# A change to a kernel

A Trainium2 kernel in raw Bass. Each change is traced through the code before it is run; then its result is given, and at the end why.

## The inputs

From the reference program:

~~~python
kernel_name = 'mk_adj_ffn_d1_adj_r2_1f863c'
_drawn_inputs = setup_inputs
def setup_inputs(seed: int=0):
    np.random.seed(seed)
    _w = jnp.asarray
    def _rec_inputs():
        import jax
        import jax.numpy as jnp
        _gk = jax.random.key(seed)
        x = -0.0002928 + 1 * jax.random.normal(jax.random.fold_in(_gk, 1), (32, 256, 256), jnp.float32)
        _a = jax.random.bernoulli(jax.random.fold_in(_gk, 2), 0.0625, (256, 256))
        adj = _a.astype(jnp.int32)
        return (x, adj)
    x, adj = _rec_inputs()
    def _L0_gnn_setup():
        import jax, jax.numpy as jnp
        import numpy as np
        D_MODEL = 256
        NUM_HEADS = 8
        D_HEAD = D_MODEL // NUM_HEADS
        B, N = (4, 1024)
        key = jax.random.key(seed)
        ks = jax.random.split(key, 10)
        s = 1.0 / np.sqrt(D_MODEL)
        inp = {'h': jax.random.normal(ks[0], (B, N, D_MODEL), dtype=jnp.float32), 'adj': jax.random.randint(ks[1], (N, N), 0, 2, dtype=jnp.int32), 'Wq': jax.random.uniform(ks[2], (D_MODEL, D_MODEL), jnp.float32, -s, s), 'bq': jax.random.uniform(ks[3], (D_MODEL,), jnp.float32, -s, s), 'Wk': jax.random.uniform(ks[4], (D_MODEL, D_MODEL), jnp.float32, -s, s), 'bk': jax.random.uniform(ks[5], (D_MODEL,), jnp.float32, -s, s), 'Wv': jax.random.uniform(ks[6], (D_MODEL, D_MODEL), jnp.float32, -s, s), 'bv': jax.random.uniform(ks[7], (D_MODEL,), jnp.float32, -s, s), 'Wo': jax.random.uniform(ks[8], (D_MODEL, D_MODEL), jnp.float32, -s, s), 'bo': jax.random.uniform(ks[9], (D_MODEL,), jnp.float32, -s, s)}
        return inp
    _L0_gnn_all = _L0_gnn_setup()
    _L0_gnn_in = {k: v for k, v in _L0_gnn_all.items() if k in ('Wq', 'bq', 'Wk', 'bk', 'Wv', 'bv', 'Wo', 'bo')}
    del _L0_gnn_all
    def _L0_ffn_setup():
        import jax, jax.numpy as jnp
        import numpy as np
        NEXPERTS = 16
        key = jax.random.key(seed)
        k1, k2, k3, k4 = jax.random.split(key, 4)
        B, S, D = (4, 1024, 256)
        E, Sets, F = (16, 4, 32)
        scale = 0.02
        return {'x': jax.random.normal(k1, (B, S, D), dtype=jnp.float32), 'controller': jax.random.normal(k2, (D, E, Sets), dtype=jnp.float32) * scale, 'f1': jax.random.normal(k3, (D, E, Sets, F), dtype=jnp.float32) * scale, 'f2': jax.random.normal(k4, (E, Sets, F, D), dtype=jnp.float32) * scale}
    _L0_ffn_all = _L0_ffn_setup()
    _L0_ffn_in = {k: v for k, v in _L0_ffn_all.items() if k in ('controller', 'f1', 'f2')}
    del _L0_ffn_all
    return {'x': x, 'adj': adj, 'L0_gnn_Wq': _L0_gnn_in['Wq'], 'L0_gnn_bq': _L0_gnn_in['bq'], 'L0_gnn_Wk': _L0_gnn_in['Wk'], 'L0_gnn_bk': _L0_gnn_in['bk'], 'L0_gnn_Wv': _L0_gnn_in['Wv'], 'L0_gnn_bv': _L0_gnn_in['bv'], 'L0_gnn_Wo': _L0_gnn_in['Wo'], 'L0_gnn_bo': _L0_gnn_in['bo'], 'L0_ffn_controller': _L0_ffn_in['controller'], 'L0_ffn_f1': _L0_ffn_in['f1'], 'L0_ffn_f2': _L0_ffn_in['f2']}
def setup_inputs(seed=0):
    import zlib
    import numpy as np
    out = dict(_drawn_inputs(seed))
    spreads = {}
    factors = {'L0_gnn_bq': 28.886, 'L0_gnn_bk': 64.0, 'L0_gnn_bv': 2.804}
    for name, (base, spread) in spreads.items():
        noise = np.random.default_rng([zlib.crc32(name.encode()), seed]).standard_normal(out[name].shape)
        drawn = base * np.exp(spread * noise) if base else spread * noise
        out[name] = jnp.asarray(drawn.astype(out[name].dtype))
    for name, factor in factors.items():
        out[name] = (out[name] * factor).astype(out[name].dtype)
    return out
~~~

## The kernel

This version passes the check below. Parts that the changes do not touch are left out, as marked.

~~~python
from contextlib import ExitStack
import numpy as np
import concourse.bass as bass
from concourse import mybir
F32 = mybir.dt.float32
F32R = mybir.dt.float32r
BF16 = mybir.dt.bfloat16
I32 = mybir.dt.int32
ALU = mybir.AluOpType
ACT = mybir.ActivationFunctionType
AX = mybir.AxisListType
P = 128
# ... lines 13 to 17 left out
def gnn_moe_kernel(nc, x, adj, Wq, bq, Wk, bk, Wv, bv, Wo, bo, controller, f1, f2, out):
    B, N, D = x.shape
    DH = D // HEADS
    KT = D // P
    QT = N // P
# ... lines 23 to 26 left out
    TILES = B * N // P
    ES = controller.shape[1] * controller.shape[2]
    F = f1.shape[3]
    CT = 16
    CHUNKS = TILES // CT
    UT = 4
    UNITS = CT // UT
    GPT = P // T
    CG = CT * GPT
    CP = CG // 2
    QUADS = ES // 4
    SLOTS = 5
    QUARTERS = P // 32
    NORMS = 4
    REGIONS = 7
    AHEAD = 2
    INNERS = 8
    PAIRS_OF_BANKS = 3
    assert D == 2 * P and N == 2 * P and DH == 32 and ES == 64 and F == 32 and CG == P and B % 4 == 0
# ... lines 46 to 50 left out
    def by_expert(c, tile, tiles, half):
        first = c * CG + GPT * tile
        return scratch[half, first:first + GPT * tiles, :].rearrange("(c two) (e d) -> (two e) c d", two=2, d=D)
# ... lines 54 to 57 left out
    with ExitStack() as ctx:
        def sb(name, shape, dt=F32):
            return ctx.enter_context(nc.sbuf_tensor(name, shape, dt))
        def sem(name):
            return ctx.enter_context(nc.semaphore(name))
        X1 = sb("X1", [P, TILES, D])
        f1s = sb("f1s", [P, KT, ES, F])
        f2s = sb("f2s", [P, QUADS, D])
        ctl = sb("ctl", [P, KT, ES])
# ... lines 67 to 72 left out
        mv2 = sb("mv2", [P, TILES, 2])
        root = sb("root", [P, 4, 2 * QT])
        roots = sb("roots", [P, 4, TILES])
        gmax = sb("gmax", [P, UT * GPT // 2])
# ... lines 77 to 96 left out
        WT = place("WT", [P, 4, KT, D])
        Vs = place("Vs", [P, 2, QT, D])
        hT = place("hT", [P, KT, N])
# ... lines 100 to 112 left out
        XS = place("XS", [P, KT, ES, CG])
        stage = place("stage", [P, SLOTS, 4, D])
        h2, permT = [None] * NORMS, [None] * REGIONS
        h2[3] = place("h2_3", [P, UT, D])
        for r in (6, 2, 5, 4, 3):
            permT[r] = place(f"permT{r}", [P, UT * P])
        assert at[0] >= attention_end
        for i in range(3):
            h2[i] = place(f"h2_{i}", [P, UT, D])
        for r in range(2):
            permT[r] = place(f"permT{r}", [P, UT * P])
        h2T = place("h2T", [P, KT, UT * P])
        inner = h2T[:, :, :].rearrange("p k (b g) -> p (k b) g", g=CG)
        permR = place("permR", [P, 2, UT * P])
        LT = place("LT", [P, UT * P // 2])
        XRlast = nc.alloc_sbuf_tensor_at("XRlast", [P, CT, 4, D], F32, offset=floor)
        XR = stage
        assert max(at[0], attention_end) <= nc.sbuf_usable_end
        banks = ctx.enter_context(nc.psum_tensor("bank", [P, 8, 512], F32))
        bank = [banks[:, i, :] for i in range(8)]
        S = bank[0:3]
        PTb = bank[4:6]
        Ob = bank[6]
        M = (bank[7], bank[3])
# ... lines 137 to 139 left out
        early_root, late_root = sem("early_root"), sem("late_root")
# ... lines 141 to 153 left out
        last_in = [sem(f"last_in{i}") for i in range(CT // 2)]
# ... lines 155 to 175 left out
        log_ready, perm_done = sem("log_ready"), sem("perm_done")
        pbt_ready = sem("pbt_ready")
        perm_saved = sem("perm_saved")
        sel_low, sel_ready = sem("sel_low"), sem("sel_ready")
        sel_dve, sel_act = sem("sel_dve"), sem("sel_act")
        in_ready = sem("in_ready")
        in_dve, in_act = sem("in_dve"), sem("in_act")
        f2_ready = sem("f2_ready")
        st_dve, st_act = sem("st_dve"), sem("st_act")
        moved = [sem(f"moved{i}") for i in range(SLOTS)]
        gathered = [sem(f"gathered{i}") for i in range(SLOTS)]
        sc_ready = sem("sc_ready")
        fin_done = sem("fin_done")
        out_done = sem("out_done")
        block = ctx.enter_context(nc.Block())
        def in_loop(n):
            return not isinstance(n, int)
        def batches(eng, body):
            body(0, 0, False)
            body(1, 1, False)
            with eng.Fori(1, B // 2 - 2) as i:
                for par in range(2):
                    body(i * 2 + par, par, False)
            for b in range(B - 4, B):
                body(b, b % 2, b == B - 1)
        def xbatch(v, b):
            return v[:, b * QT:b * QT + QT, :] if isinstance(b, int) else v[:, bass.ds(b * QT, QT), :]
        def xtile(i):
            return X1[:, i, :] if isinstance(i, int) else X1[:, bass.ds(i, 1), :].rearrange("p o d -> p (o d)")
        def prev(b):
            return b - 1
        def head(slot):
            return slot % 2 * HPG + slot // 2
        def sum_of(h, t):
            g, j = divmod(h, HPG)
            return sums[:, g, t, j:j + 1]
        def slot_of(h):
            g, j = divmod(h, HPG)
            return 2 * j + g
        def stack_landed(b, par, j):
            if isinstance(b, int) and b == 0 and j == 2:
                return first_stack, 64
            apart = 64 if par == 0 and j == 2 else 0
            return stacked[par][j], (64 * (b // 2 + 1) if isinstance(b, int) else (b - par) * 32 + 64) - apart
        def s_bank(n):
            return S[n % 3]
# ... lines 222 to 228 stand in the diff
            return bank[(7, 0, 1, 2)[s % 4]]
        def scatters(u):
            return ((), (0, 1), (2, 3, 4), (5, 6, 7))[u]
        def region(n):
            return n % REGIONS
        def chosen(tile, j):
            return permT[region(tile // UT)][:, (tile % UT * 4 + j) * 32:(tile % UT * 4 + j) * 32 + 32]
        def first_bank(q, hf):
            return 4 + 2 * ((2 * q + hf) % PAIRS_OF_BANKS) if (2 * q + hf) % PAIRS_OF_BANKS < 2 else 2
        def products(q, hf):
            b = first_bank(q, hf)
            return stage[:, q % SLOTS, 2 * hf:2 * hf + 2, :], banks[:, b:b + 2, 0:D]
        def stack_rows(par, j, r):
            chosen = (slice(0, 3, 2), slice(0, 4, 3), slice(1, 3, 1), slice(1, 4, 2))[r]
            src = parts[32 * j:32 * j + 32, par, :, :, :].rearrange("p s g n -> p s (g n)")
            return stack[32 * r:32 * r + 32, par, j, :, :].bitcast(F32), src[:, chosen, :].bitcast(F32)
        def uses_of_slot(s):
            return (QUADS - s + SLOTS - 1) // SLOTS
        def tile_slot(tile):
            return (tile + 1) % SLOTS
        def arrived(c, tile):
            first = (tile_slot(tile) - 1) % SLOTS
            per = (CT - first + SLOTS - 1) // SLOTS
            return (c * per + (tile - first) // SLOTS + 1) * 32
        def landed(c, i):
            return (c * uses_of_slot(i % SLOTS) + i // SLOTS + 1) * 16
        def relu_half(q):
            return QUADS // 2, q // 2
        @block.sync
        def _(sp):
            def load_x(b, par):
                if in_loop(b) or (b - par) * 8 > 0:
                    sp.wait_ge(x_in[par], (b - par) * 8)
                sp.dma_start(xbatch(X1, b), xbatch(xt, b)).then_inc(x_in[par], 16)
            def stack_parts(b, par):
                sp.wait_ge(q_saved, b + 1)
                sp.wait_ge(k_saved, b + 1)
                for j in range(HPG):
                    for r in range(4):
# ... lines 268 to 282 left out
            with sp.Fori(1, B // 2 - 2) as i:
# ... lines 284 to 288 left out
            sp.dma_start(LT[:, 0:KT * ES].rearrange("p (k e) -> p k e", k=KT), controller.rearrange("(t p) e s -> p t (e s)", p=P)).then_inc(ctl_in, 16)
            for b in range(B - 4, B):
# ... lines 291 to 295 left out
            spread_rows(B - 1)
            def move(c, q):
                n = c * QUADS + q
                sp.wait_ge(st_dve, n + 1)
                sp.wait_ge(st_act, n + 1)
                sp.dma_start(by_group(c, q), stage[:, q % SLOTS, :, :].rearrange("p j d -> p (j d)"))\
                    .then_inc(moved[q % SLOTS], 16)
            def gather(c, tile, half):
                if tile >= SLOTS and half == 0:
                    sp.wait_ge(sc_ready, c * (CT // 2) + (tile - SLOTS) // 2 + 1)
# ... lines 306 to 312 left out
            def store(c, s):
                n = c * (CT // 2) + s
                sp.wait_ge(fin_done, n + 1)
                tiles = slice(2 * n, 2 * n + 2)
                sp.dma_start(ot[:, tiles, :], X1[:, tiles, :]).then_inc(out_done, 16)
            EARLY = 3
            for c in range(CHUNKS):
                for q in range(QUADS):
                    move(c, q)
                for q in range(QUADS // 2 - SLOTS, QUADS // 2):
                    written(c, q)
                for i in range(EARLY):
                    if c < CHUNKS - 1:
                        written(c, QUADS - SLOTS + i)
# ... lines 327 to 329 left out
                for q in range(QUADS - SLOTS, QUADS):
# ... lines 331 to 333 left out
                for tile in range(CT):
# ... lines 335 to 337 left out
                for s in range(CT // 2):
                    store(c, s)
            for i in range(CT // 2):
# ... lines 341 to 343 left out
            for s in range(CT // 2):
                store(CHUNKS - 1, s)
            sp.wait_ge(out_done, CHUNKS * (CT // 2) * 16)
        @block.gpsimd
        def _(pool):
# ... lines 349 to 357 left out
            for j, value in enumerate((-0.5, 1.5, -1.0)):
                nc.gpsimd.memset(newton[:, j, :], value).then_inc(newton_set, 1)
            pool.wait_ge(q_saved, 1)
            pool.wait_ge(k_saved, 1)
            for r in range(4):
                nc.gpsimd.dma_start(*stack_rows(0, 2, r)).then_inc(first_stack, 16)
            pool.wait_ge(bias_done, 1)
            pool.wait_ge(newton_set, 3)
            def spread_reciprocals(b):
                pool.wait_ge(rsum_done, b + 1)
                if in_loop(b) or b > 0:
                    pool.wait_ge(turn_done, b)
                every = [P, G * QT * HPG, 32 // HPG]
                nc.gpsimd.tensor_tensor(spread[:, 0, :].rearrange("p (s d) -> p s d", d=32 // HPG),
                                        rsum[:, :, :, :].rearrange("p g t h -> p (g t h)").unsqueeze(2).broadcast_to(every),
                                        nans[:, :, :, :].rearrange("p g t h -> p (g t h)").unsqueeze(2).broadcast_to(every),
                                        ALU.mult).then_inc(spread_done, 1)
            def add_bo(b, par, last):
                pool.wait_ge(ln_done, b + 1)
                xb = xbatch(X1, b)
                nc.gpsimd.tensor_tensor(xb, xb, bob[:, :, :], ALU.add).then_inc(bo_added, 1)
            def refine(b):
                X, Y, A, C = (root[:, j, :] for j in range(4))
                marks = [0]
                def link(ins):
                    marks[0] += 1
                    ins.then_inc(pool_chain, 1)
                    pool.wait_ge(pool_chain, (b - 1) * 7 + marks[0])
                minus_half, three_halves, minus_one = (newton[:, j, :] for j in range(3))
                pool.wait_ge(guess_done, b + 1)
                link(nc.gpsimd.tensor_tensor(X, X, minus_half, ALU.mult))
                for i in range(3):
                    link(nc.gpsimd.tensor_tensor(A, Y, Y, ALU.mult))
                    link(nc.gpsimd.tensor_tensor(C, A, X, ALU.mult))
                    link(nc.gpsimd.tensor_tensor(C, C, three_halves, ALU.add))
                    link(nc.gpsimd.tensor_tensor(Y, Y, C, ALU.mult))
                link(nc.gpsimd.tensor_tensor(A, mv[:, :, 0], Y, ALU.mult))
                nc.gpsimd.tensor_tensor(shift[:, :], A, minus_one, ALU.mult).then_inc(root_done, 2)
            def clear(r):
# ... lines 397 to 403 stand in the diff
                    tile = n * UT + t
                    last = nc.gpsimd.tensor_scalar(h2[n % NORMS][:, t, :], xtile(tile), mv2[:, tile, 0:1],
                                                   roots[:, 1, tile:tile + 1], ALU.subtract, ALU.mult)
                last.then_inc(h2_done, 1)
            def batch(b, par, last):
                if in_loop(b) or b > 0:
                    spread_reciprocals(prev(b))
                if par == 1 and (in_loop(b) or b + 4 < B):
                    refine(b)
                add_bo(b, par, last)
                if isinstance(b, int) and b == B - 2:
                    pool.wait_ge(ctl_in, 16)
                    nc.gpsimd.tensor_copy(ctl[:, :, :].rearrange("p k (e half) -> p k half e", half=2),
                                          LT[:, 0:KT * ES].rearrange("p (k half e) -> p k half e", k=KT, half=2))\
                        .then_inc(ctl_done, 1)
                    pool.wait_ge(early_root, 1)
                    norm_unit(0)
                    norm_unit(1)
                if last:
                    norm_unit(2)
            batches(pool, batch)
            spread_reciprocals(B - 1)
            pool.wait_ge(hT_ready, B)
            clear(2)
            pool.wait_ge(max_done, B * 8)
            clear(3)
            pool.wait_ge(bo_added, B)
            clear(4)
            pool.wait_ge(rbc_in, 16 * QUARTERS * B)
            norm_unit(3)
            pool.wait_ge(wo_ready, B)
            clear(5)
            pool.wait_ge(onorm_done, B)
            clear(6)
            for n in range(4, CHUNKS * UNITS):
                norm_unit(n)
        @block.tensor
        def _(pe):
            pe.wait_ge(consts, 2)
            def keep_busy(times):
                for _ in range(times):
                    nc.tensor.matmul(bank[5][:, 0:P], ident[:, :], ident[:, :], start=True, stop=True)
            keep_busy(16)
            def weight_transpose(w):
                pe.wait_ge(w_in[w], 16)
                for ob in range(KT):
                    for ib in range(KT):
# ... lines 451 to 453 left out
            def bias_product():
                pe.wait_ge(setup_dve, 1)
                for k in range(KT):
                    last = nc.tensor.matmul(bank[4][:, 0:D], bvx[:, k, :], WT[:, 3, k, :], start=(k == 0), stop=(k == KT - 1))
                last.then_inc(bias_ready, 1)
            def h_transpose(b, into=M[0]):
# ... lines 460 to 462 left out
                for t in range(QT):
                    for k in range(KT):
# ... lines 465 to 467 left out
            def project(w, m, ready):
                for g in range(G):
                    for k in range(KT):
                        last = nc.tensor.matmul(m[:, g * N:g * N + N], WT[:, w, k, g * P:g * P + P], hT[:, k, :],
                                                start=(k == 0), stop=(k == KT - 1))
# ... lines 473 to 485 left out
            def v_project(b):
                pe.wait_ge(k_saved, b + 1)
                for t in range(QT):
                    for k in range(KT):
                        last = nc.tensor.matmul(M[0][:, t * D:t * D + D], hT[:, k, t * P:t * P + P], WT[:, 2, k, :],
                                                start=(k == 0), stop=(k == KT - 1))
# ... lines 492 to 538 left out
            def unit_transpose(n, ks=(bank[0], bank[1])):
                pe.wait_ge(h2_done, n + 1)
                for k in range(KT):
                    for t in range(UT):
                        last = nc.tensor.transpose(ks[k][:, t * P:t * P + P],
                                                   h2[n % NORMS][:, t, k * P:k * P + P], ident[:, :])
                last.then_inc(h2T_ready, 1)
            def logits(n, into=bank[2]):
# ... lines 547 to 549 left out
                for k in range(KT):
                    for half in range(2):
                        r = slice(64 * half, 64 * half + 64)
                        own = h2T[:, k, :].rearrange("p (c two t) -> p c two t", two=2, t=T)[:, :, half, :]
                        last = nc.tensor.matmul(into[r, 0:UT * P // 2], ctl[:, k, :], own,
                                                start=(k == 0), stop=(k == KT - 1))
                last.then_inc(log_ready, 1)
            def one_hot_transpose(n, into=bank[2]):
                pe.wait_ge(perm_done, n + 1)
                for t in range(UT):
# ... lines 560 to 577 left out
            def batch(b, par, last):
                first = isinstance(b, int) and b == 0
                late = isinstance(b, int) and b >= B - 2
# ... lines 581 to 591 left out
                    unit_transpose(0, (M[0], M[1]))
                if not last:
                    q_project(b + 1)
                if not first:
                    pv(prev(b), 1 - par, 0)
                    pv(prev(b), 1 - par, 1)
                scores(b, par, 2)
                scores(b, par, 3)
                scores(b, par, 4)
                p_transpose(b, 0)
                p_transpose(b, 1)
                if last:
                    pe.wait_ge(ctl_done, 1)
                    logits(0, M[0])
                if not last:
                    v_project(b + 1)
                scores(b, par, 5)
                scores(b, par, 6)
                scores(b, par, 7)
                p_transpose(b, 2)
                p_transpose(b, 3)
                if last:
                    one_hot_transpose(0, M[0])
                if not late:
                    h_transpose(b + 2)
                if not first:
                    o_project(prev(b), last)
                p_transpose(b, 4)
                p_transpose(b, 5)
                if last:
                    pe.wait_ge(perm_saved, 1)
                    pe.wait_ge(res_done, b)
                    unit_transpose(1, (M[0], M[1]))
            batches(pe, batch)
            p_transpose(B - 1, 6)
            p_transpose(B - 1, 7)
            logits(1, M[0])
            pv(B - 1, 1, 0)
            pv(B - 1, 1, 1)
# ... lines 631 to 652 stand in the diff
                    pe.wait_ge((in_act, in_dve)[q % 2], c * per + before + 1)
                for k in range(KT):
                    for j in range(4):
                        last = nc.tensor.matmul(bank[q % 2][32 * j:32 * j + 32, 0:CG],
                                                f1s[:, k, 4 * q + j, :], XS[:, k, row_of(4 * q + j), :],
                                                start=(k == 0), stop=(k == KT - 1))
                last.then_inc(in_ready, 1)
            def contract(c, q):
                n = c * QUADS + q
                per, before = relu_half(q)
                pe.wait_ge((in_act, in_dve)[q % 2], c * per + before + 1)
                if q == 1:
                    if c > 0:
                        pe.wait_ge(fin_done, c * (CT // 2))
                    following = min((c + 1) * UNITS, CHUNKS * UNITS - 1)
                    pe.wait_ge(perm_saved, following + 1)
                    pe.wait_ge(perm_done, min(following + AHEAD, CHUNKS * UNITS))
                for hf in range(2):
                    if 2 * q + hf >= PAIRS_OF_BANKS:
                        pe.wait_ge((st_act, st_dve)[hf], n - 1 + hf)
                    for j in (2 * hf, 2 * hf + 1):
                        r = slice(32 * j, 32 * j + 32)
                        last = nc.tensor.matmul(bank[first_bank(q, hf) + j % 2][:, 0:D], inner[r, q % INNERS, :],
                                                f2s[r, q, :], start=True, stop=True)
                    last.then_inc(f2_ready, 1)
            def scatter_last(s):
                pe.wait_ge(last_in[s], 32)
                if s > 3:
                    pe.wait_ge(fin_done, (CHUNKS - 1) * (CT // 2) + s - 3)
                for tt in range(2):
                    for j in range(4):
                        tile = (CHUNKS - 1) * CT + 2 * s + tt
                        last = nc.tensor.matmul(out_bank(s)[32 * j:32 * j + 32, tt * D:tt * D + D],
                                                chosen(tile, j), XRlast[:, 2 * s + tt, j, :],
                                                start=True, stop=True)
                last.then_inc(sc_ready, 1)
            def scatter(c, s):
                n = c * (CT // 2) + s
                if s > 0:
                    pe.wait_ge(fin_done, n)
                for tt in range(2):
                    tile = 2 * s + tt
                    pe.wait_ge(gathered[tile_slot(tile)], arrived(c, tile))
                    for j in range(4):
                        last = nc.tensor.matmul(bank[3][32 * j:32 * j + 32, tt * D:tt * D + D],
                                                chosen(c * CT + tile, j), XR[:, tile_slot(tile), j, :],
                                                start=True, stop=True)
                last.then_inc(sc_ready, 1)
            def unit(c, u):
                n = c * UNITS + u
                ahead = n + AHEAD < CHUNKS * UNITS
# ... lines 704 to 726 stand in the diff
                for q in range(QUADS):
                    if q + 1 < QUADS:
                        expand(c, q + 1)
                    contract(c, q)
            for c in range(CHUNKS):
                for u in range(UNITS):
                    unit(c, u)
                experts(c)
            for s in range(CT // 2):
                scatter_last(s)
                if s + 1 < CT // 2:
                    for _ in range(3):
                        nc.tensor.matmul(bank[5][:, 0:P], ident[:, :], ident[:, :], start=True, stop=True)
        @block.scalar
        def _(act):
            for w, W in enumerate((Wq, Wk)):
                act.dma_start(wtmp[:, 2 * w:2 * w + 2, :], W.rearrange("(t p) i -> p t i", p=P)).then_inc(w_in[w], 16)
            for t, b in ((bqs, bq), (bks, bk), (bvs, bv)):
                act.dma_start(t[:, :], b.rearrange("(g p) -> p g", p=P), allow_slow_non_contiguous=True).then_inc(b_in, 16)
            for w, W in ((2, Wv), (3, Wo)):
                act.dma_start(wtmp[:, 2 * w:2 * w + 2, :], W.rearrange("(t p) i -> p t i", p=P)).then_inc(w_in[w], 16)
            act.dma_start(bob[:, :, :], bo.partition_broadcast(P).unsqueeze(1).broadcast_to([P, 2, D])).then_inc(bo_in, 16)
            def save_weight(w):
                act.wait_ge(wt_ready, w + 1)
                nc.scalar.mul(WT[:, w, :, :], weight_bank(w)[:, :], -SCALE if w == 0 else 1.0).then_inc(wt_saved, 1)
            def save_h2T(n, ks=(bank[0], bank[1])):
                act.wait_ge(h2T_ready, n + 1)
                for k in range(KT):
                    last = nc.scalar.copy(h2T[:, k, :], ks[k][:, :])
                last.then_inc(h2T_saved, 1)
            def save_one_hot(n, src=bank[2]):
                act.wait_ge(pbt_ready, n + 1)
                nc.scalar.copy(permR[:, n % 2, :], src[:, :]).then_inc(perm_saved, 1)
            def save_hT(b, src=M[0]):
                act.wait_ge(hT_ready, b + 1)
                nc.scalar.copy(hT[:, :, :], src[:, :]).then_inc(hT_saved, 1)
            def apply_norm(b, par):
                c = QT * par
                act.wait_ge(root_done, b + 1)
# ... lines 766 to 771 left out
            def save_v(b, par):
# ... lines 773 to 775 left out
                nc.scalar.copy(Vs[:, par, :, :], M[0][:, :].rearrange("p (t d) -> p t d", t=QT)).then_inc(v_saved, 1)
# ... lines 777 to 801 left out
            def save_pt(b, h):
# ... lines 803 to 805 left out
                nc.scalar.copy(PTs[:, h, :], PTb[h % 2][:, :]).then_inc(pt_act, 1)
# ... lines 807 to 815 left out
            save_q(0, 0)
            save_k(0, 0)
            apply_norm(1, 1)
            act.wait_ge(q_saved, 1)
            act.wait_ge(k_saved, 1)
            for r in (2, 3):
                act.dma_start(*stack_rows(0, 0, r)).then_inc(stacked[0][0], 16)
            save_v(0, 0)
            save_hT(1, Ob)
            def batch(b, par, last):
                first = isinstance(b, int) and b == 0
                late = isinstance(b, int) and b >= B - 2
                if not last:
                    save_k(b + 1, 1 - par)
                if not first:
                    save_pt(prev(b), 7)
                if not late:
                    apply_norm(b + 2, par)
                exps(b, 0)
                if last:
                    save_h2T(0, (M[0], M[1]))
                if not last:
                    save_q(b + 1, 1 - par)
                exps(b, 1)
                exps(b, 2)
                save_pt(b, 1)
                exps(b, 3)
                if not last:
                    save_v(b + 1, 1 - par)
                exps(b, 4)
                exps(b, 5)
                if not late:
                    save_hT(b + 2)
                save_pt(b, 3)
                if last:
                    save_one_hot(0, M[0])
                exps(b, 6)
                exps(b, 7)
                save_pt(b, 5)
                if last:
# ... lines 856 to 875 stand in the diff
                    if q >= INNERS:
                        act.wait_ge(f2_ready, (c * QUADS + q - INNERS) * 2 + 2)
                    nc.scalar.activation(inner[:, q % INNERS, :], bank[q % 2][:, 0:CG], ACT.Relu).then_inc(in_act, 1)
                save_inner(0)
                for q in range(QUADS):
                    if q + 1 < QUADS and (q + 1) % 2 == 0:
                        save_inner(q + 1)
                    act.wait_ge(f2_ready, (c * QUADS + q) * 2 + 2)
                    s = q % SLOTS
                    if landed(c, q) > 16:
                        act.wait_ge(moved[s], landed(c, q) - 16)
                    nc.scalar.copy(*products(q, 1)).then_inc(st_act, 1)
            for c in range(CHUNKS):
                for u in range(UNITS):
                    unit(c, u)
                experts(c)
        @block.vector
        def _(dve):
            chain = [0, 0]
            def link(ins):
                chain[1] += 1
                ins.then_inc(dve_chain, 1)
                dve.wait_ge(dve_chain, chain[0] + chain[1])
            def mark(ins):
                chain[1] += 1
                ins.then_inc(dve_chain, 1)
            def chain_wait():
                dve.wait_ge(dve_chain, chain[0] + chain[1])
            def root_step(i, variance, buffer):
                X, Y, A, C = (buffer[:, j, :] for j in range(4))
                if i == 0:
                    return nc.vector.tensor_scalar(X, variance, EPS, None, ALU.add)
                if i == 1:
                    return nc.vector.tensor_scalar(Y.bitcast(I32), X.bitcast(I32), -0.5, float(0x5f3759df),
                                                   ALU.mult, ALU.add)
                if i % 3 == 2:
                    return nc.vector.scalar_tensor_tensor(A, Y, -0.5, Y, ALU.mult, ALU.mult)
                if i % 3 == 0:
                    return nc.vector.tensor_tensor(C, A, X, ALU.mult)
                return nc.vector.scalar_tensor_tensor(Y, C, 1.5, Y, ALU.add, ALU.mult)
            ROOT_STEPS = 11
            def roots_step(i, tiles, done):
                chain_wait()
                ins = root_step(i, mv2[:, tiles, 1], roots[:, :, tiles])
                if i == ROOT_STEPS - 1:
                    ins.then_inc(done, 1)
                else:
                    mark(ins)
# ... lines 924 to 943 left out
            def first_step(i, b):
                own = slice(b * QT, b * QT + QT)
                chain_wait()
                if i < ROOT_STEPS:
# ... lines 948 to 951 left out
            def step(i, b, guess=None):
# ... lines 953 to 958 left out
                elif i < ROOT_STEPS:
# ... lines 960 to 1020 left out
            def keep_statistics(b):
                chain_wait()
                tiles = slice(b * QT, b * QT + QT) if isinstance(b, int) else bass.ds(b * QT, QT)
                nc.vector.tensor_copy(mv2[:, tiles, :], mvr[:, :, :])
            def tied_logits(n, src=bank[2]):
                dve.wait_ge(log_ready, n + 1)
                mark(nc.vector.tensor_tensor(LT[:, :].rearrange("p (g t) -> p g t", t=T),
                                             src[:, 0:UT * P // 2].rearrange("p (g t) -> p g t", t=T),
                                             tie[:, :, :].broadcast_to([P, UT * GPT // 2, T]), ALU.add))
            def group_maximum():
                chain_wait()
                mark(nc.vector.tensor_reduce(gmax[:, :], LT[:, :].rearrange("p (g t) -> p g t", t=T), AX.X, ALU.max))
            def one_hot(n):
# ... lines 1034 to 1036 left out
                if n >= REGIONS:
                    dve.wait_ge(sc_ready, (n - REGIONS + 1) * (CT // 2) // UNITS)
                for half in range(2):
                    r = slice(64 * half, 64 * half + 64)
                    own = permT[region(n)][r, :].rearrange("p (c two t) -> p c two t", two=2, t=T)[:, :, half, :]
                    last = nc.vector.tensor_tensor(own, LT[r, :].rearrange("p (g t) -> p g t", t=T),
                                                   gmax[r, :].unsqueeze(2).broadcast_to([64, UT * 4, T]), ALU.is_equal)
                last.then_inc(perm_done, 1)
            for b in range(2):
                first_sums(b)
                for i in range(ROOT_STEPS + 1):
# ... lines 1048 to 1060 left out
            nc.vector.tensor_copy(bvx, bvs[:, :].unsqueeze(2).broadcast_to([P, KT, P])).then_inc(setup_dve, 1)
            sums_of(2)
            mean_variance(mv, 2 * QT)
            for i in range(ROOT_STEPS + 1):
# ... lines 1065 to 1067 left out
            nc.vector.tensor_tensor(bob[:, :, :], bob[:, :, :],
                                    bank[4][:, 0:D].unsqueeze(1).broadcast_to([P, 2, D]), ALU.add).then_inc(bias_done, 1)
# ... lines 1070 to 1074 left out
            def batch(b, par, last):
                first = isinstance(b, int) and b == 0
                ahead = par == 1 and (in_loop(b) or b + 4 < B)
                def norm_step(i):
                    if ahead:
                        if i < 2:
                            step(i, b + 3, guess_done)
                    elif isinstance(b, int) and b == B - 3 and i < ROOT_STEPS:
                        roots_step(i, slice(0, (B - 4) * QT), early_root)
                if isinstance(b, int) and b > B - 4:
# ... lines 1085 to 1092 left out
                if ahead:
# ... lines 1094 to 1106 left out
                if last:
                    tied_logits(0, M[0])
                save_pt(b, 0)
                if last:
                    group_maximum()
                norm_step(0)
                maximum(b, 5, lambda: norm_step(1))
                if last:
                    one_hot(0)
                if not first:
                    normalise(prev(b))
                norm_step(2)
                save_pt(b, 2)
                norm_step(3)
                maximum(b, 6, lambda: norm_step(4))
                norm_step(5)
                maximum(b, 7, lambda: norm_step(6))
                if not first:
                    residual(prev(b))
                norm_step(7)
                save_pt(b, 4)
                norm_step(8)
                if not first:
                    sums_of_result(prev(b), lambda: norm_step(9))
                    mean_variance(mvr, QT)
                norm_step(10)
                if not first:
                    keep_statistics(prev(b))
                reciprocals(b, lambda: norm_step(11))
            batches(dve, batch)
            chain[0], chain[1] = chain[0] + chain[1], 0
            turn(B - 1)
            save_pt(B - 1, 6)
            tied_logits(1, M[0])
            group_maximum()
            normalise(B - 1)
            one_hot(1)
            residual(B - 1)
            sums_of_result(B - 1)
# ... lines 1146 to 1157 stand in the diff
                xb = X1[:, 2 * n:2 * n + 2, :]
                product = out_bank(s) if c == CHUNKS - 1 else bank[3]
                nc.vector.tensor_tensor(xb, xb, product[:, :].rearrange("p (t d) -> p t d", t=2), ALU.add)\
                    .then_inc(fin_done, 1)
            def unit(c, u):
                n = c * UNITS + u
                ahead = n + AHEAD < CHUNKS * UNITS
                pairs = scatters(u) if c > 0 else ()
                save_selected(c, u, 0)
# ... lines 1167 to 1188 stand in the diff
                    if q >= INNERS:
                        dve.wait_ge(f2_ready, (c * QUADS + q - INNERS) * 2 + 2)
                    nc.vector.tensor_scalar(inner[:, q % INNERS, :], bank[q % 2][:, 0:CG], 0.0, None, ALU.max)\
                        .then_inc(in_dve, 1)
                for q in range(QUADS):
                    if q + 1 < QUADS and (q + 1) % 2 == 1:
                        save_inner(q + 1)
                    dve.wait_ge(f2_ready, (c * QUADS + q) * 2 + 1)
                    s = q % SLOTS
                    if landed(c, q) > 16:
                        dve.wait_ge(moved[s], landed(c, q) - 16)
                    nc.vector.tensor_copy(*products(q, 0)).then_inc(st_dve, 1)
            for c in range(CHUNKS):
                for u in range(UNITS):
                    unit(c, u)
                experts(c)
            for s in range(CT // 2):
                finish(CHUNKS - 1, s)
    return nc
_INS = ['x', 'adj', 'L0_gnn_Wq', 'L0_gnn_bq', 'L0_gnn_Wk', 'L0_gnn_bk', 'L0_gnn_Wv', 'L0_gnn_bv', 'L0_gnn_Wo',
        'L0_gnn_bo', 'L0_ffn_controller', 'L0_ffn_f1', 'L0_ffn_f2']
def kernel(**inputs):
    import concourse.bacc as _bacc
    from concourse.bass_utils import run_bass_kernel_spmd as _run
    nc = _bacc.Bacc("TRN2", target_bir_lowering=False, num_devices=1, dynamic_dma_scratch_size=1024)
    arrays, args = {}, []
    for name in _INS:
        a = np.ascontiguousarray(inputs[name])
        arrays[f"in_{name}"] = a
        args.append(nc.dram_tensor(f"in_{name}", a.shape, mybir.dt.from_np(a.dtype), kind="ExternalInput").ap())
    shape = inputs['x'].shape
    args.append(nc.dram_tensor("out_0", shape, F32, kind="ExternalOutput").ap())
    gnn_moe_kernel(nc, *args)
    r = _run(nc, [arrays], core_ids=[0])
    return r.results[0]["out_0"]
~~~

## The check

Each version is built for the chip and then run in the instruction-level simulator with its race detector on. The run must end, and the outputs must be finite and agree with the reference within bounds. A version can fail by a data race, a semaphore race, a deadlock, NaN or inf, wrong values, a read of memory that it has not written, or a refusal by the build. The simulator fills memory that was never written with NaN and refuses most reads of bytes that still belong to an earlier tile.

## Change 1, to the kernel above

~~~diff
--- before.py
+++ after.py
@@ -222,7 +222,7 @@
         def copy_selected(copy, tile, hf):
             first = GPT * tile + 4 * hf
             return copy(XS[:, :, :, first:first + 4].rearrange("p k e (j two) -> p k e j two", two=2),
-                        banks[:, 4 + 2 * hf:6 + 2 * hf, 0:2 * P].rearrange("p j (k two e) -> p k e j two", k=KT, two=2))
+                        banks[:, 4 + 2 * hf:6 + 2 * hf, tile % 2 * 2 * P:tile % 2 * 2 * P + 2 * P].rearrange("p j (k two e) -> p k e j two", k=KT, two=2))
         def weight_bank(w):
             return bank[(0, 1, 2, 6)[w]]
         def out_bank(s):
@@ -397,7 +397,7 @@
                 nc.gpsimd.memset(permT[r][:, :], 0.0).then_inc(zeroed, 1)
             def norm_unit(n):
                 if n >= NORMS:
-                    pool.wait_ge(sel_ready, (n - NORMS + 1) * UT)
+                    pool.wait_ge(sel_ready, (n - NORMS + 1) * (UT // 2))
                 if n == CHUNKS * UNITS - UNITS // 2:
                     pool.wait_ge(late_root, 1)
                 for t in range(UT):
@@ -631,22 +631,23 @@
             o_project(B - 1, True)
             pe.wait_ge(onorm_done, B)
             pe.wait_ge(perm_done, AHEAD)
-            def select(n, t):
-                tile = n * UT + t
-                if t == 0:
+            def select(n, h):
+                i = n * (UT // 2) + h
+                if h == 0:
                     pe.wait_ge(perm_saved, n + 1)
-                if t == 0 and n > 0 and n % UNITS == 0:
-                    pe.wait_ge(st_dve, n // UNITS * QUADS)
-                    pe.wait_ge(st_act, n // UNITS * QUADS)
-                for hf in range(2):
-                    if tile > 0:
-                        pe.wait_ge((sel_dve, sel_act)[hf], tile)
-                    for k in range(KT):
-                        for j in (2 * hf, 2 * hf + 1):
-                            r = slice(32 * j, 32 * j + 32)
-                            last = nc.tensor.matmul(bank[4 + j][:, k * P:k * P + P], h2[n % NORMS][r, t, k * P:k * P + P],
-                                                    permR[r, n % 2, t * P:t * P + P], start=True, stop=True)
-                    last.then_inc((sel_low, sel_ready)[hf], 1)
+                if i > 0:
+                    pe.wait_ge(sel_dve, i)
+                    pe.wait_ge(sel_act, i)
+                for t in (2 * h, 2 * h + 1):
+                    for hf in range(2):
+                        for k in range(KT):
+                            for j in (2 * hf, 2 * hf + 1):
+                                r = slice(32 * j, 32 * j + 32)
+                                c = t % 2 * 2 * P + k * P
+                                last = nc.tensor.matmul(bank[4 + j][:, c:c + P], h2[n % NORMS][r, t, k * P:k * P + P],
+                                                        permR[r, n % 2, t * P:t * P + P], start=True, stop=True)
+                        if t % 2 == 1:
+                            last.then_inc((sel_low, sel_ready)[hf], 1)
             def expand(c, q):
                 if q > 1:
                     per, before = relu_half(q - 2)
@@ -704,23 +705,22 @@
                 pairs = scatters(u) if c > 0 else ()
                 if ahead:
                     unit_transpose(n + AHEAD)
-                select(n, 0)
+                if u == 0 and c > 0:
+                    pe.wait_ge(st_dve, c * QUADS)
+                    pe.wait_ge(st_act, c * QUADS)
                 if n + 1 < CHUNKS * UNITS:
                     one_hot_transpose(n + 1)
+                select(n, 0)
                 if pairs:
                     scatter(c - 1, pairs[0])
-                select(n, 1)
                 if ahead:
                     logits(n + AHEAD)
-                select(n, 2)
-                if pairs:
-                    scatter(c - 1, pairs[1])
-                select(n, 3)
-                if len(pairs) > 2:
-                    scatter(c - 1, pairs[2])
+                select(n, 1)
+                for s in pairs[1:]:
+                    scatter(c - 1, s)
             def experts(c):
-                pe.wait_ge(sel_dve, (c + 1) * CT)
-                pe.wait_ge(sel_act, (c + 1) * CT)
+                pe.wait_ge(sel_dve, (c + 1) * (CT // 2))
+                pe.wait_ge(sel_act, (c + 1) * (CT // 2))
                 if c == 0:
                     pe.wait_ge(ffn_in, 16 * 2)
                 expand(c, 0)
@@ -856,20 +856,21 @@
                     save_h2T(1, (M[0], M[1]))
             batches(act, batch)
             save_pt(B - 1, 7)
-            def save_selected(c, u, t):
-                act.wait_ge(sel_ready, c * CT + u * UT + t + 1)
-                copy_selected(nc.scalar.copy, u * UT + t, 1).then_inc(sel_act, 1)
+            def save_selected(c, u, h):
+                i = (c * UNITS + u) * (UT // 2) + h
+                act.wait_ge(sel_ready, i + 1)
+                for t in (2 * h, 2 * h + 1):
+                    last = copy_selected(nc.scalar.copy, u * UT + t, 1)
+                last.then_inc(sel_act, 1)
             def unit(c, u):
                 n = c * UNITS + u
                 ahead = n + AHEAD < CHUNKS * UNITS
                 if ahead:
                     save_h2T(n + AHEAD)
-                save_selected(c, u, 0)
                 if n + 1 < CHUNKS * UNITS:
                     save_one_hot(n + 1)
+                save_selected(c, u, 0)
                 save_selected(c, u, 1)
-                save_selected(c, u, 2)
-                save_selected(c, u, 3)
             def experts(c):
                 def save_inner(q):
                     act.wait_ge(in_ready, c * QUADS + q + 1)
@@ -1146,12 +1147,15 @@
             mean_variance(mvr, QT)
             keep_statistics(B - 1)
             mark(nc.vector.memset(newt[:, :], 0.0))
-            def save_selected(c, u, t):
-                dve.wait_ge(sel_low, c * CT + u * UT + t + 1)
-                copy_selected(nc.vector.tensor_copy, u * UT + t, 0).then_inc(sel_dve, 1)
-            def late_root_steps(c, u, t):
-                if c == 0 and u * UT + t < ROOT_STEPS:
-                    roots_step(u * UT + t, slice((B - 4) * QT, TILES), late_root)
+            def save_selected(c, u, h):
+                i = (c * UNITS + u) * (UT // 2) + h
+                dve.wait_ge(sel_low, i + 1)
+                for t in (2 * h, 2 * h + 1):
+                    last = copy_selected(nc.vector.tensor_copy, u * UT + t, 0)
+                last.then_inc(sel_dve, 1)
+            def late_root_steps(c, u, i):
+                if c == 0 and 3 * u + i < ROOT_STEPS:
+                    roots_step(3 * u + i, slice((B - 4) * QT, TILES), late_root)
             def finish(c, s):
                 n = c * (CT // 2) + s
                 dve.wait_ge(sc_ready, n + 1)
@@ -1167,22 +1171,17 @@
                 late_root_steps(c, u, 0)
                 if pairs:
                     finish(c - 1, pairs[0])
-                save_selected(c, u, 1)
+                if ahead:
+                    tied_logits(n + AHEAD)
                 late_root_steps(c, u, 1)
                 if ahead:
-                    tied_logits(n + AHEAD)
-                save_selected(c, u, 2)
+                    group_maximum()
                 late_root_steps(c, u, 2)
-                if pairs:
-                    finish(c - 1, pairs[1])
-                if ahead:
-                    group_maximum()
-                save_selected(c, u, 3)
-                late_root_steps(c, u, 3)
                 if ahead:
                     one_hot(n + AHEAD)
-                if len(pairs) > 2:
-                    finish(c - 1, pairs[2])
+                save_selected(c, u, 1)
+                for s in pairs[1:]:
+                    finish(c - 1, s)
             def experts(c):
                 def save_inner(q):
                     dve.wait_ge(in_ready, c * QUADS + q + 1)
~~~

### Trace

1. Hunks in order.
- `copy_selected`: the PSUM read in banks 4-7 moves to columns `tile % 2 * 2 * P`, 256 wide.
- `norm_unit`: the `sel_ready` threshold becomes `(n-3)*2`.
- PE `select(n, h)`: two tiles per call. It waits on both `sel_dve` and `sel_act` at `i`, and increments `sel_low`/`sel_ready` once per pair. The `st_*` waits leave it.
- PE `unit`: the `st_*` waits stand after `unit_transpose`, `one_hot_transpose(n+1)` precedes `select(n,0)`, and two scatters go to the end. `experts` waits for `(c+1)*8`.
- ACT: `save_selected(c,u,h)` makes two copies, and `save_one_hot(n+1)` goes first.
- DVE: pair-wise `save_selected`, late root steps indexed `3*u+i`, and `tied_logits`, `group_maximum`, `one_hot` before `save_selected(c,u,1)`, with finishes after it.

2. Shapes. CG = 16*GPT = 128 gives GPT = 8 and T = 16. TILES = 64, CHUNKS = 4, UNITS = 4, QUADS = 16. For t=0 the columns are `c` = 0 and 128; for t=1, 256 and 384, ending at 512. One bank is 2 KiB, or 512 fp32, so the pair fills it exactly. The copy reads 0:256 for even tiles and 256:512 for odd ones, and `u*UT+t` has the parity of t. The order (k two e) matches k*P, so the values fit.

3. Does `start=True` on t=1 spoil t=0 in the same bank? The Trainium skill's PSUM page says that `first_mm` clears written bits over the bank and quadrants, not data. Each product is one matmul with K=32 rows and nothing accumulates on it later. Row tile j writes only bank 4+j, so two row tiles never share a bank. This is clean.

4. Can a reader meet a writer in banks 4-7? `sel_low` comes after t odd, hf=0, when banks 4 and 5 are finished; the remaining hf=1 matmuls write 6 and 7. MATMULs complete in program order, so the one increment covers t=0 too. The next call waits `sel_dve >= i` and `sel_act >= i`. Values: select(0,0) has i=0, select(0,1) i=1, select(5,1) i=11, select(15,1) i=31. The savers wait i+1 and increment once after their second copy, on strict FIFO engines. At the end of chunk 3, `experts` waits 32, which is 16 units times 2. Contract q=0 can then write 4-7.

5. h2 reuse. `norm_unit(4)` waits for sel_ready 2, which is unit 0 complete; `norm_unit(15)` waits 24, units 0..11, where 11 is the last user of slot 3. `sel_ready` is the last increment of the pair, so hf=0 reads are also finished.

6. Moved `st_*` waits. `one_hot_transpose` writes bank 2, which contract products also use. At c>0, u=0 the waits `c*QUADS` stand before it, then before select. `unit_transpose(n+2)` writes banks 0 and 1; those belong to expand, and contract waited for `in_act`/`in_dve` on them. It preceded the old `st_*` waits as well.

7. Is bank 2 safe between one-hot and logits inside a unit? `one_hot_transpose(n+1)` waits perm_done n+2, so DVE has read logits(n+1) out of bank 2. Then logits(n+2) needs `save_one_hot(n+1)` finished. The head of `logits` is left out, but the diff keeps the order one_hot_transpose(n+1), then logits(n+2). In addition select(n,1), after logits, would prove it too late, so the proof rests on the unprinted wait. The old code likewise had only select(n,0) and select(n,1) around it: select(n,1) waited sel_act for tile 4n, which ACT copied before `save_one_hot(n+1)`, so it gave no such order. No ordering for this pair is removed.

8. permR. `save_one_hot(n+1)` overwrites slot (n+1)%2, last read by select(n-1). It waits for pbt_ready n+2, from a transpose issued after those matmuls, and PE completes matmuls in order. At n=0, one_hot_transpose(1) now comes before select(0,0). Its bank 2 was a score bank, and select(0,0) waited only perm_saved 1, already waited in the last batch. So no order is lost.

9. Does the reorder close a cycle in a plain unit? PE: unit_transpose(n+2), one_hot_transpose(n+1) (perm_done n+2, given in DVE unit n-1), select(n,0), scatter, logits, select(n,1). ACT: save_h2T, save_one_hot(n+1), fed before select, then the two copies. DVE: save_selected 0, finish, tied_logits (fed by logits, before select(n,1)), one_hot, save_selected 1. Select(n,1) needs only the h=0 copies. Nothing points backward.

10. The sharper question is `one_hot(n)` waiting for `(n-6)*2` scatters, now before the later finishes.
- Unit 5: one_hot(7) needs sc_ready 2. Scatter 0 gives 1; scatter 1 follows select(5,1) and needs fin_done 1, and finish 0 already precedes one_hot on DVE. Reached.
- Unit 6: one_hot(8) needs 4. It starts at 2; scatter 2 gives 3, finish 2 gives fin_done 3, scatter 3 gives 4. Scatter 4 needs finish 3, which is after one_hot but is not needed by it.
- Unit 7: one_hot(9) needs 6. It starts at 5 and scatter 5 gives 6.
- Unit 8: needs 8, all done. Units 9, 10, 11 need 10, 12, 14 from 8, 10, 13, the same pattern. Unit 13: needs 18 from 16, as unit 5.

Gathers for scatter 3 use tiles 6 and 7, with sc_ready waits of c*8+1 and c*8+2, both already met. The chain is live in every unit, with unit 6 having exactly no slack.

11. The scatters and bank 3. Each waits `fin_done >= n` for s>0, with finishes in the same order on DVE. For c>0, contract q=1 waits fin_done c*8, reached by unit u=3's finishes 5, 6, 7. Its perm_saved 4c+5 and perm_done 4c+6 come from ACT and DVE unit 4c+3.

12. Late roots. `3*u+i` runs 0..11, the guard stops at 10, so all 11 steps run in order once; step 10 at u=3, i=1 increments `late_root`. `norm_unit(14)` waits on it and reads tiles 56..63. Each step has its chain_wait. Pool needs it first for unit_transpose(14) in unit 12. No cycle.

13. LT and gmax. tied_logits(n+2) overwrites LT after one_hot(n+1), whose completion PE awaited before issuing logits(n+2). group_maximum chain-waits. `one_hot` now follows it with no copy between when c>0; its first lines are left out. A copy is no semaphore wait, so the old code needed one there as well.

14. XS. Copies of chunk c wait on selects that follow all expand(c-1) matmuls. Hidden users of the halved semaphores, if any, cannot be checked; the printed ones all match.

15. Weighing. The riskiest new arrangement is `one_hot(n+AHEAD)` ahead of `save_selected(c, u, 1)` and the later finishes. It is closed by PE's select(n,1) needing only the h=0 copies and by `finish(c - 1, pairs[0])` standing earlier. The double-width bank use closes on both engines' waits at `i`. The remaining doubt is in unprinted waits. The forecast is a pass.

Verdict before the run: it passes the check (chance of passing: 88 in 100).

### Result

The version passed the check. It also gave the right result on a Trainium2 chip.

## Why change 1 passed

A near version failed with a data race:

~~~text
PsumBankConflict: PSUM bank conflict (core 0): PE WRITE(bank) and the earlier Activation READ(bank) both use PSUM bank 2, partitions 0-31, and nothing orders them: the earlier instruction is Activation instruction #967 and engine PE is only synchronized with Activation instructions through #966.
Prior Instruction I-5128 : ACT TensorCopy wait:S[moved4]>=32 out=[dt.float32@stage_64_set+4608:[[5120, 128], [1, 512]]] in=[dt.float32@bank_set+1024:[[4096, 128], [512, 2], [1, 256]]]  update:S[st_act]++1
[cut]
~~~

From that version to this one:

~~~diff
--- before.py
+++ after.py
@@ -636,7 +636,4 @@
                 if h == 0:
                     pe.wait_ge(perm_saved, n + 1)
-                if h == 0 and n > 0 and n % UNITS == 0:
-                    pe.wait_ge(st_dve, n // UNITS * QUADS)
-                    pe.wait_ge(st_act, n // UNITS * QUADS)
                 if i > 0:
                     pe.wait_ge(sel_dve, i)
@@ -709,4 +706,7 @@
                 if ahead:
                     unit_transpose(n + AHEAD)
+                if u == 0 and c > 0:
+                    pe.wait_ge(st_dve, c * QUADS)
+                    pe.wait_ge(st_act, c * QUADS)
                 if n + 1 < CHUNKS * UNITS:
                     one_hot_transpose(n + 1)
~~~

The easiest place to break is PE's `one_hot_transpose(n + 1)`, now issued before `select(n, 0)` and writing bank 2. Expert products use that bank too: `first_bank(14, 1)` gives (28+1) % 3 = 2, so quad 14's upper half sits in banks 2 and 3 until ACT's `nc.scalar.copy(*products(q, 1))` has read it. The last contract does not cover that copy. For c = 0, q = 15 it waits only for `st_act` 14, and quad 14's copy gives 15.

The moved `pe.wait_ge(st_act, c * QUADS)` covers it: 16 at unit 4, before bank 2 is written. In the near version those waits were still inside `select`, behind the transpose. Its message names an ACT read of `bank_set+1024` (column 1024, bank 2), with `moved4` >= 32 and an update of `st_act`. Slot 14 % 5 = 4 and `landed(0, 14) - 16` = 32 match quad 14 of chunk 0. The PE instruction is not printed beyond its write to bank 2; it is likely the first `one_hot_transpose` of unit 4.

The rule comes from the message, and the Trainium skill's PSUM page agrees: two engines may not use one bank and quadrant unordered. The pair-wide selects hold through PE's waits on `sel_dve` and `sel_act` at `i`.

The trace in hindsight. Step 6 decided it: bank 2 is shared with contract products and the `st_*` waits now stand before the transpose. It did not work out which copy was uncovered (quad 14, upper half).

Step 11 is false at c = 3: "perm_saved 4c+5 and perm_done 4c+6" gives 17 and 18, while the `min` caps make both 16. Step 12 is false where `norm_unit(14)` "reads tiles 56..63": it reads 56 to 59; the late root steps cover 56 to 63.

Steps 7 and 13 rested on the left-out heads of `logits` and `one_hot`. The pass shows that the simulator's race detector found no missing order there; the chip run gave the right result but proves no ordering.

To carry over. When a PE write to a shared PSUM bank is moved ahead of a call that contained waits, check that the waits for the bank's last readers move ahead with it, and count whether the preceding phase already covers its final copies.
